# Key-major attention scores: the additive masks on TensorE give way to zeroing the exponentials on GpSimd, with mask set-up and the segment schedule adjusted

A Trainium2 kernel in raw Bass, reviewed for correctness before it was run.

## The reference

~~~python
import numpy as np
import jax
import jax.numpy as jnp
def _softmax(x, axis=-1):
    return jax.nn.softmax(x, axis=axis)
def _gelu(x):
    return jax.nn.gelu(x, approximate=True)
def _silu(x):
    return jax.nn.silu(x)
def _sigmoid(x):
    return jax.nn.sigmoid(x)
def _layernorm(x, axis=-1, eps=1e-05):
    m = jnp.mean(x, axis=axis, keepdims=True)
    v = jnp.var(x, axis=axis, keepdims=True)
    return (x - m) / jnp.sqrt(v + eps)
def _scatter_add(tgt, idx, src, axis=0):
    return tgt.at[idx].add(src)
def _segment_sum(src, seg, n):
    return jax.ops.segment_sum(src, seg, n)
kernel_name = 'mk_decoder_postln_d1_seqx_r4_727fcc'
def setup_inputs(seed: int=0):
    np.random.seed(seed)
    _w = jnp.asarray
    def _rec_inputs():
        import jax
        import jax.numpy as jnp
        _rk = jax.random.key(seed)
        x = -0.0002928 + 1 * jax.random.normal(jax.random.fold_in(_rk, 1), (8, 256, 256), jnp.float32)
        _lenS = 256 - jax.random.randint(jax.random.fold_in(_rk, 7), (8,), 0, max(1, 256 // 4) + 1, jnp.int32)
        _lenS2 = 256 - jax.random.randint(jax.random.fold_in(_rk, 8), (8,), 0, max(1, 256 // 4) + 1, jnp.int32)
        _ctx_1024P = jax.random.normal(jax.random.fold_in(_rk, 11), (8, 16, 256), jnp.float32)
        _ctx_1024c = jax.random.dirichlet(jax.random.fold_in(_rk, 511), 0.3 * jnp.ones((16,), jnp.float32), (8, 256))
        _ctx_1024t = jnp.einsum('bsk,bkd->bsd', _ctx_1024c, _ctx_1024P)
        _ctx_1024t = _ctx_1024t * jax.lax.rsqrt(jnp.mean(jnp.square(_ctx_1024t)) + 1e-12) * 0.953939
        ctx_1024 = -1.39393e-06 + 0.999914 * (_ctx_1024t + 0.3 * jax.random.normal(jax.random.fold_in(_rk, 611), (8, 256, 256), jnp.float32))
        return (x, ctx_1024)
    x, ctx_1024 = _rec_inputs()
    def _L0_attn_setup():
        import jax, jax.numpy as jnp
        import numpy as np
        B, T, D = (2, 512, 256)
        H, W = (16, 64)
        HD = D // H
        key = jax.random.key(seed)
        ks = jax.random.split(key, 5)
        s = 0.02
        return {'x': jax.random.normal(ks[0], (B, T, D), dtype=jnp.float32), 'Wqkv': jax.random.normal(ks[1], (3 * D, D), dtype=jnp.float32) * s, 'bqkv': jax.random.normal(ks[2], (3 * D,), dtype=jnp.float32) * s, 'Wo': jax.random.normal(ks[3], (D, D), dtype=jnp.float32) * s, 'bo': jax.random.normal(ks[4], (D,), dtype=jnp.float32) * s}
    _L0_attn_all = _L0_attn_setup()
    _L0_attn_in = {k: v for k, v in _L0_attn_all.items() if k in ('Wqkv', 'bqkv', 'Wo', 'bo')}
    del _L0_attn_all
    def _L0_xattn_setup():
        import jax, jax.numpy as jnp
        import numpy as np
        NUM_HEADS = 16
        EMBED = 256
        ATTN = 256
        HEAD_DIM = ATTN // NUM_HEADS
        NEG = -2.0 ** 32 + 1.0
        LN_EPS = 1e-05
        def _layer_norm(x, gamma, beta):
            mu = jnp.mean(x, axis=-1, keepdims=True)
            var = jnp.mean(jnp.square(x - mu), axis=-1, keepdims=True)
            return (x - mu) * jax.lax.rsqrt(var + LN_EPS) * gamma + beta
        key = jax.random.key(seed)
        ks = jax.random.split(key, 12)
        B, S = (2, 512)
        scale_in = 1.0 / np.sqrt(EMBED)
        return {'query': jax.random.normal(ks[0], (B, S, EMBED), jnp.float32), 'key': jax.random.normal(ks[1], (B, S, EMBED), jnp.float32), 'value': jax.random.normal(ks[2], (B, S, EMBED), jnp.float32), 'Wq': jax.random.normal(ks[3], (EMBED, ATTN), jnp.float32) * scale_in, 'bq': jnp.zeros((ATTN,), jnp.float32), 'Wk': jax.random.normal(ks[4], (EMBED, ATTN), jnp.float32) * scale_in, 'bk': jnp.zeros((ATTN,), jnp.float32), 'Wv': jax.random.normal(ks[5], (EMBED, ATTN), jnp.float32) * scale_in, 'bv': jnp.zeros((ATTN,), jnp.float32), 'gamma': jnp.ones((ATTN,), jnp.float32), 'beta': jnp.zeros((ATTN,), jnp.float32)}
    _L0_xattn_all = _L0_xattn_setup()
    _L0_xattn_in = {k: v for k, v in _L0_xattn_all.items() if k in ('Wq', 'bq', 'Wk', 'bk', 'Wv', 'bv', 'gamma', 'beta')}
    del _L0_xattn_all
    def _L0_ffn_setup():
        import jax, jax.numpy as jnp
        import numpy as np
        NUM_GROUPS = 2
        EXPERT_CAPACITY = 160
        NUM_SELECTED = 2
        key = jax.random.key(seed)
        k1, k2, k3, k4 = jax.random.split(key, 4)
        B, S, H, E, F = (4, 512, 256, 8, 1024)
        return {'input_emb': jax.random.normal(k1, (B, S, H), dtype=jnp.float32), 'w_router': jax.random.normal(k2, (H, E), dtype=jnp.float32) * 0.02, 'wi': jax.random.normal(k3, (E, H, F), dtype=jnp.float32) * 0.02, 'wo': jax.random.normal(k4, (E, F, H), dtype=jnp.float32) * 0.02}
    _L0_ffn_all = _L0_ffn_setup()
    _L0_ffn_in = {k: v for k, v in _L0_ffn_all.items() if k in ('w_router', 'wi', 'wo')}
    del _L0_ffn_all
    return {'x': x, 'ctx_1024': ctx_1024, 'L0_attn_Wqkv': _L0_attn_in['Wqkv'], 'L0_attn_bqkv': _L0_attn_in['bqkv'], 'L0_attn_Wo': _L0_attn_in['Wo'], 'L0_attn_bo': _L0_attn_in['bo'], 'L0_xattn_Wq': _L0_xattn_in['Wq'], 'L0_xattn_bq': _L0_xattn_in['bq'], 'L0_xattn_Wk': _L0_xattn_in['Wk'], 'L0_xattn_bk': _L0_xattn_in['bk'], 'L0_xattn_Wv': _L0_xattn_in['Wv'], 'L0_xattn_bv': _L0_xattn_in['bv'], 'L0_xattn_gamma': _L0_xattn_in['gamma'], 'L0_xattn_beta': _L0_xattn_in['beta'], 'L0_ffn_w_router': _L0_ffn_in['w_router'], 'L0_ffn_wi': _L0_ffn_in['wi'], 'L0_ffn_wo': _L0_ffn_in['wo']}
def reference(x, ctx_1024, L0_attn_Wqkv, L0_attn_bqkv, L0_attn_Wo, L0_attn_bo, L0_xattn_Wq, L0_xattn_bq, L0_xattn_Wk, L0_xattn_bk, L0_xattn_Wv, L0_xattn_bv, L0_xattn_gamma, L0_xattn_beta, L0_ffn_w_router, L0_ffn_wi, L0_ffn_wo):
    import jax
    import jax.numpy as jnp
    def _L0_attn_ref(x, Wqkv, bqkv, Wo, bo):
        import jax, jax.numpy as jnp
        import numpy as np
        B, T, D = (2, 512, 256)
        H, W = (16, 64)
        HD = D // H
        b, t, d = x.shape
        qkv = x @ Wqkv.T + bqkv
        qkv = qkv.reshape(b, t, 3, H, HD)
        q = jnp.transpose(qkv[:, :, 0], (0, 2, 1, 3))
        k = jnp.transpose(qkv[:, :, 1], (0, 2, 1, 3))
        v = jnp.transpose(qkv[:, :, 2], (0, 2, 1, 3))
        scores = jnp.einsum('bhid,bhjd->bhij', q, k) / jnp.sqrt(jnp.float32(HD))
        i = jnp.arange(t)[:, None]
        j = jnp.arange(t)[None, :]
        mask = (j <= i) & (j >= i - (W - 1))
        scores = jnp.where(mask, scores, -jnp.inf)
        probs = jax.nn.softmax(scores, axis=-1)
        y = jnp.einsum('bhij,bhjd->bhid', probs, v)
        y = jnp.transpose(y, (0, 2, 1, 3)).reshape(b, t, d)
        return y @ Wo.T + bo
    def _L0_xattn_ref(query, key, value, Wq, bq, Wk, bk, Wv, bv, gamma, beta):
        import jax, jax.numpy as jnp
        import numpy as np
        NUM_HEADS = 16
        EMBED = 256
        ATTN = 256
        HEAD_DIM = ATTN // NUM_HEADS
        NEG = -2.0 ** 32 + 1.0
        LN_EPS = 1e-05
        def _layer_norm(x, gamma, beta):
            mu = jnp.mean(x, axis=-1, keepdims=True)
            var = jnp.mean(jnp.square(x - mu), axis=-1, keepdims=True)
            return (x - mu) * jax.lax.rsqrt(var + LN_EPS) * gamma + beta
        B, S, _ = query.shape
        H, D = (NUM_HEADS, HEAD_DIM)
        q = jax.nn.relu(query @ Wq + bq)
        k = jax.nn.relu(key @ Wk + bk)
        v = jax.nn.relu(value @ Wv + bv)
        qh = q.reshape(B, S, H, D)
        kh = k.reshape(B, S, H, D)
        vh = v.reshape(B, S, H, D)
        scores = jnp.einsum('bqhd,bkhd->bhqk', qh, kh) / jnp.sqrt(jnp.float32(D))
        causal = jnp.tril(jnp.ones((S, S), jnp.bool_))
        scores = jnp.where(causal[None, None], scores, jnp.float32(NEG))
        probs = jax.nn.softmax(scores, axis=-1)
        out = jnp.einsum('bhqk,bkhd->bqhd', probs, vh).reshape(B, S, H * D)
        out = out + q
        return _layer_norm(out, gamma, beta)
    def _L0_ffn_ref(input_emb, w_router, wi, wo):
        import jax, jax.numpy as jnp
        import numpy as np
        NUM_GROUPS = 2
        EXPERT_CAPACITY = 160
        NUM_SELECTED = 2
        B, S, H = input_emb.shape
        E = w_router.shape[1]
        G = NUM_GROUPS
        T = B * S // G
        C = EXPERT_CAPACITY
        K = NUM_SELECTED
        x = input_emb.reshape(G, T, H)
        router_logits = jnp.einsum('gth,he->gte', x.astype(jnp.float32), w_router.astype(jnp.float32))
        router_probs = jax.nn.softmax(router_logits, axis=-1)
        gate, idx = jax.lax.top_k(router_probs, K)
        mask = jax.nn.one_hot(idx, E, dtype=jnp.float32)
        mask_kt = jnp.swapaxes(mask, 1, 2).reshape(G, K * T, E)
        pos = jnp.cumsum(mask_kt, axis=1) * mask_kt - 1.0
        pos = jnp.swapaxes(pos.reshape(G, K, T, E), 1, 2)
        disp_k = jax.nn.one_hot(pos, C, dtype=jnp.float32) * mask[..., None]
        dispatch = disp_k.sum(axis=2)
        combine = jnp.einsum('gtk,gtkec->gtec', gate, disp_k)
        expert_in = jnp.einsum('gtec,gth->egch', dispatch, x)
        h = jax.nn.relu(jnp.einsum('egch,ehf->egcf', expert_in, wi))
        expert_out = jnp.einsum('egcf,efh->egch', h, wo)
        y = jnp.einsum('gtec,egch->gth', combine, expert_out)
        return y.reshape(B, S, H)
    x = _layernorm(x + _L0_attn_ref(x, L0_attn_Wqkv, L0_attn_bqkv, L0_attn_Wo, L0_attn_bo), axis=-1)
    x = _layernorm(x + _L0_xattn_ref(x, ctx_1024, ctx_1024, L0_xattn_Wq, L0_xattn_bq, L0_xattn_Wk, L0_xattn_bk, L0_xattn_Wv, L0_xattn_bv, L0_xattn_gamma, L0_xattn_beta), axis=-1)
    x = _layernorm(x + _L0_ffn_ref(x, L0_ffn_w_router, L0_ffn_wi, L0_ffn_wo), axis=-1)
    return x
_drawn_inputs = setup_inputs
def setup_inputs(seed=0):
    import zlib
    import numpy as np
    out = dict(_drawn_inputs(seed))
    spreads = {'L0_xattn_bq': (0.0, 0.1),
     'L0_xattn_bk': (0.0, 2.0),
     'L0_xattn_bv': (0.0, 0.1),
     'L0_xattn_gamma': (1.0, 0.2),
     'L0_xattn_beta': (0.0, 0.1)}
    factors = {'L0_attn_bqkv': 5.039}
    for name, (base, spread) in spreads.items():
        noise = np.random.default_rng([zlib.crc32(name.encode()), seed]).standard_normal(out[name].shape)
        drawn = base * np.exp(spread * noise) if base else spread * noise
        out[name] = jnp.asarray(drawn.astype(out[name].dtype))
    for name, factor in factors.items():
        out[name] = (out[name] * factor).astype(out[name].dtype)
    return out
~~~

## The kernel before

This version passed the check below.

Parts that the change does not touch are left out, as marked.

~~~python
from contextlib import ExitStack
import concourse.bass as bass
from concourse import mybir
F32 = mybir.dt.float32
BF16 = mybir.dt.bfloat16
U32 = mybir.dt.uint32
ALU = mybir.AluOpType
ACT = mybir.ActivationFunctionType
AX = mybir.AxisListType.X
P = 128
B, T, D = 8, 256, 256
H, HD, WIN = 16, 16, 64
C = D // P
HC = H // C
QT = T // P
NT = B * QT
G = H // 4
Q_SLOTS = (0, 1, 0, 1, 2, 0)
K_SLOTS = (0, 0, 1, 1, 0, 2)
SIDE = len(Q_SLOTS) * 16
KR = 6 * HD
MR = 3
KEYS0 = {"s": 192, "c": 256}
JOBS = 3 * G
E, TOPK, CAP, F = 8, 2, 160, 1024
GROUPS = 2
GB = B // GROUPS
GT = NT // GROUPS
SLOTS = GROUPS * CAP
FC = F // P
FULL = SLOTS // P
REST = SLOTS - FULL * P
NG = E * TOPK * GT
BAD = 4096.0
NEG = -3.0e38
EPS = 1e-5
UNITS = [("s", 0), ("s", 1), ("s", 2), ("s", 3), ("c", 0), ("s", 4), ("c", 1), ("s", 5), ("c", 2), ("s", 6), ("c", 3), ("s", 7),
         ("c", 4), ("c", 5), ("c", 6), ("c", 7)]
UNIT_OF = {u: k for k, u in enumerate(UNITS)}
PAIRS = 4
TOK = 3
X1S = 4
def first_slot(k):
    return JOBS * k + (2 if k >= 4 else 0)
def in_order():
    plan = []
    def add(slot, name, k, n=0):
        plan.append((slot, len(plan), name, k, n))
    for k, (layer, b) in enumerate(UNITS):
        n0 = first_slot(k)
        if layer == "s":
            for at, name in ((-26, "LX"), (-19, "QS"), (-18, "SQ"), (-17.5, "KS"), (-16.5, "SK"), (8.5, "VS"), (20, "XB"),
                             (34, "Y2"), (35, "WO"), (36, "R3"), (36.8, "L3")):
                add(n0 + at, name, k)
        else:
            for at, name in ((-26, "LC"), (-19, "KC"), (-18, "CK"), (-11.5, "XC"), (-10.2, "QC"), (-9.2, "SC"), (10, "VC"),
                             (33.3, "FQ"), (34.4, "R1"), (35.2, "L1"), (36.4, "R2"), (37.2, "L2"), (38.5, "XR"), (40, "RT")):
                add(n0 + at, name, k)
        for j in range(JOBS):
            add(n0 + j, "N", k, j)
            add(n0 + 18 + j, "T", k, j)
        add(n0 + 12, "MP", k)
        add(n0 + 13.2, "MT", k)
        for g in range(G):
            add(n0 + 22.2 + 3 * g, "PV", k, g)
        add(n0 + 32.6, "YA", k)
        add(n0 + 32.9, "YB", k)
    for n in range(GROUPS):
        end = first_slot(UNIT_OF[("c", (n + 1) * GB - 1)]) + 41
        for at, name in ((0, "GA"), (1, "GP"), (2, "GC"), (3, "GD")):
            add(end + at, name, n)
    for i in range(2):
        add(first_slot(12 + i) + 30.5, "WL", i)
    return [seg[2:] for seg in sorted(plan)]
PLAN = in_order()
WORK_SEGS = ("QS", "KS", "VS", "KC", "XC", "QC", "VC", "FQ", "XR", "RT", "MT", "YA", "YB", "Y2", "WO", "GP")
WB = 3
WORK_TURN = {seg: (i % WB, i // WB) for i, seg in enumerate(seg for seg in PLAN if seg[0] in WORK_SEGS)}
XB = 6
PAIR_JOBS = [(kind, i, n) for i in range(2) for kind, count in (("h", FC), ("y", FULL + 1)) for n in range(count)]
PER_BANK = [len(PAIR_JOBS[b::XB]) for b in range(XB)]
def expert_turn(job, it):
    kind, i, n = job
    if kind == "x":
        return XB + n, it * 2 + i
    n = PAIR_JOBS.index(job)
    return n % XB, it * PER_BANK[n % XB] + n // XB
def attention_and_experts(nc: bass.Bass, a, out):
    with ExitStack() as ctx:
        def sb(name, shape, dt=F32):
            return ctx.enter_context(nc.sbuf_tensor(name, shape, dt))
        def sem(name):
            return ctx.enter_context(nc.semaphore(name))
        def sems(name, n):
            return [sem(f"{name}{i}") for i in range(n)]
        work = [ctx.enter_context(nc.psum_tensor(f"work{i}", [P, 512], F32)) for i in range(WB)]
        nat = [ctx.enter_context(nc.psum_tensor(f"nat{i}", [P, 512], F32)) for i in range(2)]
        byk = [ctx.enter_context(nc.psum_tensor(f"byk{i}", [P, 512], F32)) for i in range(2)]
        pv = ctx.enter_context(nc.psum_tensor("pv", [P, 512], F32))
        ident = sb("ident", [P, P])
        identb = sb("identb", [P, P], BF16)
        causal_q = sb("causal_q", [P, 1, P], BF16)
        window_q = sb("window_q", [P, 1, P], BF16)
        window_q1 = sb("window_q1", [P, 1, 192], BF16)
        causal_k = sb("causal_k", [P, 1, P], BF16)
        window_k0 = sb("window_k0", [P, 1, 192], BF16)
        window_k1 = sb("window_k1", [P, 1, P], BF16)
        mq0 = {"s": window_q, "c": causal_q}
        mq1 = {"s": window_q1, "c": causal_q}
        mk0 = {"s": window_k0, "c": causal_k}
        mk1 = {"s": window_k1, "c": causal_k}
        ws = sb("ws", [P, C, 3 * D])
        woT = sb("woT", [P, C, D])
        wc = {n: sb(f"w{n}_c", [P, C, D]) for n in "qkv"}
        bias = sb("bias", [P, 4 * C])
        rows = sb("rows", [P, 5, D])
        bv = {"s": rows[:, 0, :], "c": rows[:, 1, :]}
        bo, gamma, beta = (rows[:, i, :] for i in (2, 3, 4))
        wr = sb("wr", [P, C, 8])
        xres = sb("xres", [P, NT, D])
        xT = sb("xT", [P, TOK, C, T])
        cT = sb("cT", [P, TOK, C, T])
        fq = sb("fq", [P, X1S, C, T])
        fk = sb("fk", [P, C, T])
        resq = sb("resq", [P, C, T])
        res_sk = sb("res_sk", [P, C, T])
        resk = sb("resk", [P, C, T])
        parts = {k: sb(f"parts_{k}", [P, 2, 3, C, T], BF16) for k in "qk"}
        PAIR_U = H * T
        arena = sb("arena", [P, PAIRS * PAIR_U])
        stack = {}
        for i in range(PAIRS):
            for n, side in enumerate("qk"):
                at = i * PAIR_U + n * PAIR_U // 2
                stack[side, i] = arena[:, at:at + PAIR_U // 2].bitcast(BF16).rearrange("p (h t) -> p h t", h=H)
        vone = {layer: sb(f"v_{layer}", [P, 2, QT, H, 32]) for layer in "sc"}
        negm = sb("negm", [P, 2, QT, H])
        rm = sb("rm", [P, QT, H])
        mp = sb("mp", [P, 2, QT, P], BF16)
        mT = sb("mT", [MR * H, 2, T], BF16)
        probs = sb("probs", [P, 2, 4, 384])
        yT = sb("yT", [P, G, T])
        rec = sb("rec", [P, QT, H])
# ... lines 144 to 175 left out
        wi, wo, hT, xe, xeT = [], [], [], [], []
        at = 0
        for i in range(2):
            for group, size, lead in ((wi, C * F, C), (wo, FC * D, FC)):
                group.append(arena[:, at:at + size].rearrange("p (c n) -> p c n", c=lead))
                at += size
        for group, size, lead in ((hT, FC * SLOTS, FC), (xe, (FULL + 1) * D, FULL + 1), (xeT, C * SLOTS, C)):
            for i in range(2):
                group.append(arena[:, at:at + size].rearrange("p (c n) -> p c n", c=lead))
                at += size
        assert at <= PAIRS * PAIR_U
        YE = FULL * D + P
        old_tokens = xT[:, :, :, :].rearrange("p s c t -> p (s c t)")
        ye = [old_tokens[:, i * YE:(i + 1) * YE] for i in range(2)]
        got = arena[:, 0:NT * TOPK * D].rearrange("p (n d) -> p n d", d=D)
        old_ctx = cT[:, :, :, :].rearrange("p s c t -> p (s c t)")
        last_stats = old_ctx[:, 0:NT * 6].rearrange("p (t s) -> p t s", s=6)
        last_mv = old_ctx[:, NT * 6:NT * 8].rearrange("p (t s) -> p t s", s=2)
        last_rstd, last_log, last_newton = (old_ctx[:, NT * i:NT * (i + 1)] for i in (8, 9, 10))
        x_dram = nc.dram_tensor("expert_x", [E * SLOTS, D], F32).ap()
        y_dram = nc.dram_tensor("expert_y", [E * SLOTS + 1, D], F32).ap()
        ws_in = sem("ws_in"); bias_in = sem("bias_in"); w_s_v_in = sem("w_s_v_in"); rows_in = sem("rows_in"); w_s_o_in = sem("w_s_o_in")
        wc_in = {n: sem(f"w_c_{n}_in") for n in "qkv"}; wr_in = sem("wr_in"); xres_in = sem("xres_in")
        x_in = sems("x_in", TOK); c_in = sems("c_in", TOK)
        cleared = sem("cleared"); zeros_ready = sem("zeros_ready")
        ident_ready = sem("ident_ready"); masks_ready = sem("masks_ready"); pool_consts = sem("pool_consts"); ones_ready = sem("ones_ready")
        v_ones = sem("v_ones"); eps_ready = sem("eps_ready")
        work_full = sems("work_full", WB); work_free = sems("work_free", WB)
        nat_full = sems("nat_full", 2); nat_free = sems("nat_free", 2)
        byk_full = sems("byk_full", 2); exp_ready = sem("exp_ready")
        pv_full = sem("pv_full"); yT_ready = sem("yT_ready")
        part0 = {side: sem(f"part0_{side}") for side in "qk"}
        split = {side: sem(f"split_{side}") for side in "qk"}
        stacked = {side: sems(f"stacked_{side}", PAIRS) for side in "qk"}
        v_sum = sem("v_sum"); v_ready = sem("v_ready")
        mp_ready = sem("mp_ready"); m_rows = sems("m_rows", 2)
        xb_ready = sem("xb_ready"); ynat_ready = sem("ynat_ready")
        x1_ready = sem("x1_ready"); x1b_ready = sem("x1b_ready"); x2_ready = sem("x2_ready")
        var_ready = {n: sem(f"var_ready_{n}") for n in ("s", "c", "out")}
        lnv_ready = {n: sem(f"lnv_ready_{n}") for n in ("s", "c", "out")}
        rstd_ready = {n: sem(f"rstd_ready_{n}") for n in ("s", "c", "out")}
        dve_seq = sem("dve_seq"); pool_seq = sem("pool_seq")
        routed = sem("routed"); get_ready = sem("get_ready"); diff_ready = sem("diff_ready"); expd_ready = sem("expd_ready")
        choice_ready = sem("choice_ready"); put_done = sem("put_done"); got_sem = sems("got", B // 2)
        wi_in = sems("wi_in", 2); wo_in = sems("wo_in", 2); xe_in = sems("xe_in", 2)
        ex_full = sems("ex_full", XB + C); ex_free = sems("ex_free", XB + C)
        y_stored = sems("y_stored", 2)
        out_ready = sem("out_ready"); out_stored = sem("out_stored")
        def wait(eng, semaphore, value):
            if value > 0:
# ... lines 226 to 235 left out
        def last_t(eng, k):
            eng.wait_ge(byk_full[(JOBS - 1) % 2], (JOBS * k + JOBS - 1) // 2 + 1)
        def walk(handlers):
            for name, k, n in PLAN:
                f = handlers.get(name)
# ... lines 241 to 249 left out
        def _(sp):
            sp.dma_start(ws[:, :, 0:2 * D], a["w_s_qk"]).then_inc(ws_in, 16)
            def LX(k, n, layer, b):
# ... lines 253 to 255 left out
                if b == 0:
                    sp.dma_start(bias[:, :], a["bias"]).then_inc(bias_in, 16)
            def LC(k, n, layer, b):
                if b >= TOK:
                    computed(sp, "VC", UNIT_OF["c", b - TOK])
# ... lines 261 to 311 left out
        def _(pe):
# ... lines 313 to 316 left out
            def transposes(bank, srcs):
                for i, src in enumerate(srcs):
                    last = nc.tensor.transpose(bank[:, i * P:(i + 1) * P], src, ident[:, :])
                return last
            def by_feature(bank, w, m0, tokens):
                for m in range(C):
                    for c in range(C):
                        last = nc.tensor.matmul(bank[:, m * T:(m + 1) * T], w[:, c, m0 + m * P:m0 + (m + 1) * P], tokens[:, c, :],
                                                start=(c == 0), stop=(c == C - 1))
                return last
            def by_token(bank, w, n0, tokens):
                for t in range(QT):
                    for c in range(C):
                        last = nc.tensor.matmul(bank[:, t * D:(t + 1) * D], tokens[:, c, t * P:(t + 1) * P], w[:, c, n0:n0 + D],
                                                start=(c == 0), stop=(c == C - 1))
                return last
            def QS(k, n, layer, b):
                if b == 0:
                    pe.wait_ge(ws_in, 16)
                pe.wait_ge(x_in[b % TOK], 16 * (b // TOK + 1))
                work_job("QS", k, lambda bank: by_feature(bank, ws, 0, xT[:, b % TOK, :, :]))
            def KS(k, n, layer, b):
                work_job("KS", k, lambda bank: by_feature(bank, ws, D, xT[:, b % TOK, :, :]))
            def VS(k, n, layer, b):
                if b == 0:
                    pe.wait_ge(w_s_v_in, 16)
                work_job("VS", k, lambda bank: by_token(bank, ws, 2 * D, xT[:, b % TOK, :, :]))
            def KC(k, n, layer, b):
                if b == 0:
                    pe.wait_ge(wc_in["k"], 16)
                pe.wait_ge(c_in[b % TOK], 16 * (b // TOK + 1))
                work_job("KC", k, lambda bank: by_feature(bank, wc["k"], 0, cT[:, b % TOK, :, :]))
            def VC(k, n, layer, b):
                if b == 0:
                    pe.wait_ge(wc_in["v"], 16)
                work_job("VC", k, lambda bank: by_token(bank, wc["v"], 0, cT[:, b % TOK, :, :]))
            def XC(k, n, layer, b):
                pe.wait_ge(x1_ready, b + 1)
                work_job("XC", k, lambda bank: transposes(
                    bank, [x1[:, b % X1S, t, c * P:(c + 1) * P] for c in range(C) for t in range(QT)]))
            def QC(k, n, layer, b):
                if b == 0:
                    pe.wait_ge(wc_in["q"], 16)
                emptied(pe, "XC", k)
                work_job("QC", k, lambda bank: by_feature(bank, wc["q"], 0, x1_T))
            def bank_scores(bank, mask, heads, w, at, emit_pair):
                mw = mask.shape[2]
                nc.tensor.matmul(bank[:, 0:heads * w].rearrange("p (h t) -> p h t", t=w)[:, :, at:at + mw], identb[:, :],
                                 mask[:, :, :].broadcast_to([P, heads, mw]), start=True, stop=False, skip_group_check=True)
                for i in range(heads):
                    lhsT, rhs = emit_pair(i)
                    last = nc.tensor.matmul(bank[:, i * w:(i + 1) * w], lhsT, rhs, start=False, stop=(i == heads - 1), skip_group_check=True)
                return last
            def N(k, j, layer, b):
                q, ks = stack["q", k % PAIRS], stack["k", k % PAIRS]
                if j == 0:
                    if k == 0:
                        pe.wait_ge(masks_ready, 1)
                    pe.wait_ge(stacked["q"][k % PAIRS], SIDE * (k // PAIRS + 1))
                    pe.wait_ge(stacked["k"][k % PAIRS], SIDE * (k // PAIRS + 1))
                job = JOBS * k + j
                wait(pe, nat_free[job % 2], job // 2)
                g, i = divmod(j, 3)
                bank = nat[job % 2]
                if i == 0:
                    h0 = 4 * g
                    last = bank_scores(bank, mq0[layer], 4, P, 0, lambda h: (q[0:KR, h0 + h, 0:P], ks[0:KR, h0 + h, 0:P]))
                else:
                    h0, w = 4 * g + 2 * (i - 1), KEYS0[layer]
                    last = bank_scores(bank, mq1[layer], 2, w, w - mq1[layer].shape[2],
                                       lambda h: (q[0:KR, h0 + h, P:T], ks[0:KR, h0 + h, T - w:T]))
                last.then_inc(nat_full[job % 2], 1)
            def MT(k, n, layer, b):
                pe.wait_ge(mp_ready, k + 1)
                def emit(bank):
                    o = bank[:, :].bitcast(BF16)
                    for t in range(QT):
                        last = nc.tensor.transpose(o[:, t * P:(t + 1) * P], mp[:, k % 2, t, :], identb[:, :])
                    return last
                work_job("MT", k, emit)
            def T_(k, j, layer, b):
                q, ks = stack["q", k % PAIRS], stack["k", k % PAIRS]
                if j == 0:
                    pe.wait_ge(m_rows[k % 2], 16 * MR * (k // 2 + 1))
                    if k < PAIRS:
                        pe.wait_ge(ones_ready, k + 1)
                job = JOBS * k + j
                wait(pe, exp_ready, job - 1)
                g, i = divmod(j, 3)
                bank = byk[job % 2]
                if i < 2:
                    h0, w = 4 * g + 2 * i, KEYS0[layer]
                    last = bank_scores(bank, mk0[layer], 2, w, 0, lambda h: (ks[0:KR + MR, h0 + h, 0:P], q[0:KR + MR, h0 + h, 0:w]))
                else:
                    h0 = 4 * g
                    last = bank_scores(bank, mk1[layer], 4, P, 0, lambda h: (ks[0:KR + MR, h0 + h, P:T], q[0:KR + MR, h0 + h, P:T]))
                last.then_inc(byk_full[job % 2], 1)
            def PV(k, g, layer, b):
                pe.wait_ge(exp_ready, JOBS * k + 3 * g + 3)
                if g == 0:
                    if layer == "s":
                        emptied(pe, "VS", k)
                    else:
                        pe.wait_ge(v_ready, b + 1)
                if g % 2 == 0:
                    wait(pe, yT_ready, (G * k + g) // 2)
                o = (g % 2) * T
                for kt in range(QT):
                    for j in range(4):
                        cols, src = ((0, KEYS0[layer]), (0, KEYS0[layer])) if kt == 0 else ((P, T), (256, 384))
                        last = nc.tensor.matmul(pv[32 * j:32 * j + 32, o + cols[0]:o + cols[1]], vone[layer][:, b % 2, kt, 4 * g + j, :],
                                                probs[:, g % 2, j, src[0]:src[1]], start=(kt == 0), stop=(kt == QT - 1),
                                                skip_group_check=True)
                last.then_inc(pv_full, 1)
            def Y1(name, t):
                def handle(k, n, layer, b):
                    pe.wait_ge(yT_ready, 2 * (k + 1))
                    work_job(name, k, lambda bank: transposes(bank, [yT[:, g, t * P:(t + 1) * P] for g in range(G)]))
                return handle
            def FQ(k, n, layer, b):
                work_job("FQ", k, lambda bank: transposes(
                    bank, [fq[:, b % X1S, c, t * P:(t + 1) * P] for t in range(QT) for c in range(C)]))
            def Y2(k, n, layer, b):
                pe.wait_ge(ynat_ready, b + 1)
                work_job("Y2", k, lambda bank: transposes(
                    bank, [ynat["s"][:, t, c * P:(c + 1) * P] for c in range(C) for t in range(QT)]))
            def WO(k, n, layer, b):
                if b == 0:
                    pe.wait_ge(w_s_o_in, 16)
                emptied(pe, "Y2", k)
                work_job("WO", k, lambda bank: by_token(bank, woT, 0, yn_T))
            def XR(k, n, layer, b):
                pe.wait_ge(x2_ready, b + 1)
                work_job("XR", k, lambda bank: transposes(
                    bank, [xres[:, b * QT + t, c * P:(c + 1) * P] for c in range(C) for t in range(QT)]))
            def RT(k, n, layer, b):
                if b == 0:
                    pe.wait_ge(wr_in, 16)
                emptied(pe, "XR", k)
                def emit(bank):
                    for t in range(QT):
# ... lines 458 to 529 left out
        def _(act):
# ... lines 531 to 554 left out
            def KS(k, n, layer, b):
                parts_free("k", k)
                biased(parts["k"][:, k % 2, 0, :, :], "KS", k, C, ACT.Identity).then_inc(part0["k"], 1)
            def QC(k, n, layer, b):
                if b >= X1S:
                    computed(act, "FQ", UNIT_OF["c", b - X1S])
                parts_free("q", k)
                biased(parts["q"][:, k % 2, 0, :, :], "QC", k, 2 * C, ACT.Relu).then_inc(part0["q"], 1)
                biased(fq[:, b % X1S, :, :], "QC", k, 2 * C, ACT.Relu).then_inc(released("QC", k), 1)
            def KC(k, n, layer, b):
                parts_free("k", k)
                if b > 0:
                    act.wait_ge(split["k"], UNIT_OF["c", b - 1] + 1)
                biased(parts["k"][:, k % 2, 0, :, :], "KC", k, 3 * C, ACT.Relu).then_inc(part0["k"], 1)
                biased(fk[:, :, :], "KC", k, 3 * C, ACT.Relu).then_inc(released("KC", k), 1)
            def copy_out(name, dst, prior=None):
                def handle(k, n, layer, b):
# ... lines 572 to 576 left out
            def MT(k, n, layer, b):
                bank = computed(act, "MT", k)
                wait(act, m_rows[k % 2], 16 * MR * (k // 2))
                nc.scalar.activation(mT[:, k % 2, :], bank[0:MR * H, :].bitcast(BF16)[:, 0:T], ACT.Copy).then_inc(released("MT", k), 1)
            def T_(k, j, layer, b):
                job = JOBS * k + j
                g, i = divmod(j, 3)
                n0 = KEYS0[layer]
                if i == 0:
                    wait(act, pv_full, G * k + g - 1)
                act.wait_ge(byk_full[job % 2], job // 2 + 1)
                bank = byk[job % 2]
                if i < 2:
                    dst, src = probs[:, g % 2, 2 * i:2 * i + 2, 0:n0], bank[:, 0:2 * n0].rearrange("p (a b) -> p a b", a=2)
                else:
                    dst, src = probs[:, g % 2, :, 256:384], bank[:, :].rearrange("p (a b) -> p a b", a=4)
                nc.scalar.activation(dst, src, ACT.Exp, scale=0.25).then_inc(exp_ready, 1)
            def PV(k, g, layer, b):
                if g % 2 == 0:
                    return
# ... lines 597 to 601 left out
            def rstd_of(norm, number, y, variance, log):
# ... lines 603 to 607 left out
                nc.scalar.activation(y, log, ACT.Exp, scale=-0.5).then_inc(rstd_ready[norm], 1)
            def R1(k, n, layer, b):
                rstd_of("c", 2 * b, rstd["c"][:, :], mv["c"][:, :, 1], lnv["c"][:, :])
            def R2(k, n, layer, b):
                rstd_of("c", 2 * b + 1, rstd["c"][:, :], mv["c"][:, :, 1], lnv["c"][:, :])
            def R3(k, n, layer, b):
                rstd_of("s", b, rstd["s"][:, :], mv["s"][:, :, 1], lnv["s"][:, :])
            def GC(n, _, layer, b):
                act.wait_ge(diff_ready, n + 1)
                nc.scalar.activation(expd[:, n * GT:(n + 1) * GT, :], diff[:, n * GT:(n + 1) * GT, :], ACT.Exp).then_inc(expd_ready, 1)
# ... lines 618 to 647 left out
        def _(dve):
            V = nc.vector
# ... lines 650 to 674 left out
            def SK(k, n, layer, b):
                split_psum("k", "KS", k, b, C, res_sk)
            def SC(k, n, layer, b):
                dve.wait_ge(part0["q"], k + 1)
                emptied(dve, "QC", k)
# ... lines 680 to 692 left out
            def VS(k, n, layer, b):
                v_out("VS", k, layer, b).then_inc(released("VS", k), 1)
            def VC(k, n, layer, b):
                v_out("VC", k, layer, b).then_inc(released("VC", k), 1)
            def N(k, j, layer, b):
                job = JOBS * k + j
# ... lines 699 to 703 left out
                else:
                    w = KEYS0[layer]
                    dst = negm[:, k % 2, 1, 4 * g + 2 * i - 2:4 * g + 2 * i]
                    src = bank[:, 0:2 * w].rearrange("p (h k) -> p h k", h=2)
                V.tensor_reduce(dst, src, AX, ALU.max, negate=True).then_inc(nat_free[job % 2], 1)
            def MP(k, n, layer, b):
                for i in range(2):
                    dve.wait_ge(nat_free[i], JOBS // 2 * (k + 1))
                if k >= 2:
                    computed(dve, "MT", k - 2)
# ... lines 714 to 733 left out
            def Y1(name, t):
# ... lines 735 to 747 left out
                return handle
            def FQ(k, n, layer, b):
                bank = computed(dve, "FQ", k)
                for name in ("YA", "YB"):
                    emptied(dve, name, k)
                for t in range(QT):
# ... lines 754 to 756 left out
                    i = V.tensor_tensor(o, q, y, ALU.add)
                i.then_inc(released("FQ", k), 1)
                emptied(dve, "FQ", k)
                moments("c")
# ... lines 761 to 766 left out
                link(i)
            def L1(k, n, layer, b):
                refine("c", 2 * b)
                dve.wait_ge(x1b_ready, b + 1)
# ... lines 771 to 775 left out
            def scaled(layer, dst_of):
# ... lines 777 to 779 left out
                return i
            def L2(k, n, layer, b):
                refine("c", 2 * b + 1)
                scaled("c", lambda t: xres[:, b * QT + t, :]).then_inc(x2_ready, 1)
            def WO(k, n, layer, b):
                bank = computed(dve, "WO", k)
                dve.wait_ge(xb_ready, b + 1)
                V.tensor_tensor(r["s"][:, :, :], bank[:, :].rearrange("p (t d) -> p t d", t=QT), xres[:, b * QT:(b + 1) * QT, :],
                                ALU.add).then_inc(released("WO", k), 1)
                emptied(dve, "WO", k)
                moments("s")
            def L3(k, n, layer, b):
                refine("s", b)
                scaled("s", lambda t: x1[:, b % X1S, t, :]).then_inc(x1_ready, 1)
            def RT(k, n, layer, b):
                bank = computed(dve, "RT", k)
                V.tensor_copy(logits[:, b * QT:(b + 1) * QT, :], bank[:, 0:QT * 8].rearrange("p (t e) -> p t e", t=QT))\
                    .then_inc(released("RT", k), 1)
            def GA(n, _, layer, b):
                emptied(dve, "RT", UNIT_OF["c", (n + 1) * GB - 1])
# ... lines 800 to 815 left out
                for k in range(TOPK):
                    i = V.scalar_tensor_tensor(out=slot[:, n, k * GT:(k + 1) * GT], in0=idxf[:, tiles, k],
                                               scalar=float(SLOTS), in1=gbase[:, n, k * GT:(k + 1) * GT], op0=ALU.mult, op1=ALU.add)
            def GC(n, _, layer, b):
                bank = computed(dve, "GP", n)
                upto, sums = bank[:, 0:NG], bank[:, NG:2 * NG]
# ... lines 822 to 848 left out
            for e in range(E):
# ... lines 850 to 853 left out
                ex_take(("y", i, 0), it, lambda bank: V.tensor_copy(ye[i][:, 0:D], bank[:, 0:D]))
                ex_take(("y", i, FULL), it, lambda bank: V.tensor_copy(ye[i][:, FULL * D:YE], bank[:, 0:P]))
            def combine(n):
                dve.wait_ge(got_sem[n], 4 * TOPK * 16)
                tiles = range(4 * n, 4 * n + 4)
                for k in range(TOPK):
                    for t in tiles:
                        i = V.scalar_tensor_tensor(out=xres[:, t, :], in0=got[:, t * TOPK + k, :], scalar=gates[:, t, k:k + 1],
                                                   in1=xres[:, t, :], op0=ALU.mult, op1=ALU.add)
                    link(i)
                for t in tiles:
# ... lines 865 to 880 left out
                finish(n - 1)
            finish(B // 2 - 1)
        @block.gpsimd
        def _(pool):
            g_ = nc.gpsimd
            seq = [0]
            def link(ins):
                seq[0] += 1
                ins.then_inc(pool_seq, 1)
                pool.wait_ge(pool_seq, seq[0])
            def keep(m, base, cm, step):
                return g_.affine_select(out=m[:, :, :], in_=m[:, :, :], compare_op=ALU.is_ge, fill=NEG, base=base,
                                        pattern=[[0, 1], [step, m.shape[2]]], channel_multiplier=cm)
            g_.memset(ident[:, :], 0.0)
            g_.memset(identb[:, :], 0.0)
            for m in (causal_q, window_q, window_q1, causal_k, window_k0, window_k1):
                last = g_.memset(m[:, :, :], 0.0)
            link(last)
            g_.affine_select(out=identb[:, :], in_=identb[:, :], compare_op=ALU.not_equal, fill=1.0, base=0,
                             pattern=[[-1, P]], channel_multiplier=1)
            g_.affine_select(out=ident[:, :], in_=ident[:, :], compare_op=ALU.not_equal, fill=1.0, base=0,
                             pattern=[[-1, P]], channel_multiplier=1).then_inc(ident_ready, 1)
            keep(causal_q, 0, 1, -1)
            keep(window_q, 0, 1, -1)
            keep(window_q1, P - WIN, 1, -1)
            keep(causal_k, 0, -1, 1)
            keep(window_k0, 0, -1, 1)
            link(keep(window_k1, 0, -1, 1))
            keep(window_q, WIN - 1, -1, 1)
            keep(window_q1, -1, -1, 1)
            keep(window_k0, WIN - 1, 1, -1)
            keep(window_k1, WIN - 1, 1, -1).then_inc(masks_ready, 1)
            pool.wait_ge(masks_ready, 1)
            for i in range(PAIRS):
                g_.memset(stack["k", i][KR:KR + MR, :, :], 1.0).then_inc(ones_ready, 1)
                pool.wait_ge(ones_ready, i + 1)
            g_.memset(zeros[:, :], 0.0).then_inc(zeros_ready, 1)
            g_.memset(onesb[:, :], 1.0)
            g_.memset(tri[:, :], 1.0)
            g_.memset(goes_on[:, :], 1.0)
            for n in range(GROUPS):
                g_.memset(gbase[:, n, :], float(n * CAP - 1))
            link(g_.iota(iota_e[:, :], [[1, E]], base=0, channel_multiplier=0, allow_small_or_imprecise_dtypes=True))
            link(g_.memset(goes_on[:, :].rearrange("p (a b) -> p a b", b=TOPK * GT)[:, :, 0:1], 0.0))
            g_.affine_select(out=tri[:, :], in_=tri[:, :], compare_op=ALU.is_ge, fill=0.0, base=0,
                             pattern=[[1, P]], channel_multiplier=-1).then_inc(pool_consts, 1)
            def CK(k, n, layer, b):
                pool.wait_ge(part0["k"], k + 1)
                emptied(pool, "KC", k)
                wait(pool, split["k"], k)
                p = [parts["k"][:, k % 2, i, :, :] for i in range(3)]
                link(g_.tensor_tensor(resk[:, :, :], fk[:, :, :], p[0], ALU.subtract))
                link(g_.tensor_copy(p[1], resk[:, :, :]))
                g_.tensor_tensor(p[2], resk[:, :, :], p[1], ALU.subtract).then_inc(split["k"], 1)
            def XB(k, n, layer, b):
                if b == 0:
                    pool.wait_ge(xres_in, 16)
                if b == 0:
                    pool.wait_ge(rows_in, 16)
                x_b = xres[:, b * QT:(b + 1) * QT, :]
                g_.tensor_tensor(x_b, x_b, bo.unsqueeze(1).broadcast_to([P, QT, D]), ALU.add).then_inc(xb_ready, 1)
            def XC(k, n, layer, b):
                pool.wait_ge(x1_ready, b + 1)
                computed(pool, "XC", k)
                x1_b = x1[:, b % X1S, :, :]
                g_.tensor_tensor(x1_b, x1_b, beta.unsqueeze(1).broadcast_to([P, QT, D]), ALU.add).then_inc(x1b_ready, 1)
            def VC(k, n, layer, b):
                emptied(pool, "VC", k)
                v = vone["c"][:, b % 2, :, :, 0:HD]
                g_.tensor_scalar(v, v, 0.0, None, ALU.max).then_inc(v_ready, 1)
            def GC(n, _, layer, b):
                pool.wait_ge(routed, n + 1)
                pool.wait_ge(cleared, 32)
                pool.wait_ge(x2_ready, GB * (n + 1))
                for tile in range(n * GT, (n + 1) * GT):
                    for k in range(TOPK):
                        col = n * (TOPK * GT) + k * GT + tile % GT
                        pool.indirect_dma_start(out=x_dram, out_offset=bass.IndirectOffsetOnAxis(ap=put[:, col:col + 1], axis=0),
                                                in_=xres[:, tile, :], in_offset=None, bounds_check=E * SLOTS - 1, oob_is_err=False)\
                            .then_inc(put_done, 16)
            walk({"CK": CK, "XB": XB, "XC": XC, "VC": VC, "GC": GC})
            pool.wait_ge(get_ready, GROUPS)
            for i in range(2):
                pool.wait_ge(y_stored[i], (E // 2) * 48)
            for tile in range(NT):
                for k in range(TOPK):
                    col = (tile // GT) * (TOPK * GT) + k * GT + tile % GT
                    pool.indirect_dma_start(out=got[:, tile * TOPK + k, :], out_offset=None, in_=y_dram,
                                            in_offset=bass.IndirectOffsetOnAxis(ap=get[:, col:col + 1], axis=0))\
                        .then_inc(got_sem[tile // 4], 16)
def by_partition(a):
    import numpy as np
    n, m = a.shape
    return np.ascontiguousarray(a.reshape(n // P, P, m).transpose(1, 0, 2))
def by_place_in_head(a):
    import numpy as np
    shape = a.shape[:-1]
    return np.ascontiguousarray(np.moveaxis(a.reshape(shape + (HC, C, HD)), (-3, -2, -1), (-1, -3, -2)).reshape(shape + (D,)))
def laid_out(i):
    import numpy as np
# ... lines 981 to 998 left out
def kernel(**inputs):
# ... lines 1000 to 1004 left out
    for name, array in laid_out({name: np.asarray(array) for name, array in inputs.items()}).items():
        arrays[f"in_{name}"] = np.ascontiguousarray(array)
        a[name] = nc.dram_tensor(f"in_{name}", array.shape, mybir.dt.from_np(array.dtype), kind="ExternalInput").ap()
    out = nc.dram_tensor("out", [B, T, D], F32, kind="ExternalOutput").ap()
# ... lines 1009 to 1012 left out
~~~

## The change

The key-major score jobs no longer spend a masking matmul per bank. `bank_products` writes the raw products, ScalarE exponentiates them, and a new GpSimd handler `T_` zeroes the entries outside the causal triangle or the 64-wide window with `affine_select`. PV then waits on a new `probs_ready` semaphore instead of `exp_ready`. The three key-side mask tensors are removed, their set-up is shortened, and several plan offsets move later to leave room for the extra GpSimd stage.

~~~diff
--- before.py
+++ after.py
@@ -49,23 +49,23 @@
     for k, (layer, b) in enumerate(UNITS):
         n0 = first_slot(k)
         if layer == "s":
             for at, name in ((-26, "LX"), (-19, "QS"), (-18, "SQ"), (-17.5, "KS"), (-16.5, "SK"), (8.5, "VS"), (20, "XB"),
-                             (34, "Y2"), (35, "WO"), (36, "R3"), (36.8, "L3")):
+                             (34.4, "Y2"), (35.3, "WO"), (36.2, "R3"), (36.9, "L3")):
                 add(n0 + at, name, k)
         else:
-            for at, name in ((-26, "LC"), (-19, "KC"), (-18, "CK"), (-11.5, "XC"), (-10.2, "QC"), (-9.2, "SC"), (10, "VC"),
-                             (33.3, "FQ"), (34.4, "R1"), (35.2, "L1"), (36.4, "R2"), (37.2, "L2"), (38.5, "XR"), (40, "RT")):
+            for at, name in ((-26, "LC"), (-19, "KC"), (-18, "CK"), (-11, "XC"), (-9.8, "QC"), (-8.9, "SC"), (10, "VC"),
+                             (33.7, "FQ"), (34.7, "R1"), (35.4, "L1"), (36.4, "R2"), (37.2, "L2"), (38.5, "XR"), (40, "RT")):
                 add(n0 + at, name, k)
         for j in range(JOBS):
             add(n0 + j, "N", k, j)
             add(n0 + 18 + j, "T", k, j)
         add(n0 + 12, "MP", k)
         add(n0 + 13.2, "MT", k)
         for g in range(G):
-            add(n0 + 22.2 + 3 * g, "PV", k, g)
-        add(n0 + 32.6, "YA", k)
-        add(n0 + 32.9, "YB", k)
+            add(n0 + 23 + 3 * g, "PV", k, g)
+        add(n0 + 33.1, "YA", k)
+        add(n0 + 33.3, "YB", k)
     for n in range(GROUPS):
         end = first_slot(UNIT_OF[("c", (n + 1) * GB - 1)]) + 41
         for at, name in ((0, "GA"), (1, "GP"), (2, "GC"), (3, "GD")):
             add(end + at, name, n)
@@ -101,15 +101,10 @@
         identb = sb("identb", [P, P], BF16)
         causal_q = sb("causal_q", [P, 1, P], BF16)
         window_q = sb("window_q", [P, 1, P], BF16)
         window_q1 = sb("window_q1", [P, 1, 192], BF16)
-        causal_k = sb("causal_k", [P, 1, P], BF16)
-        window_k0 = sb("window_k0", [P, 1, 192], BF16)
-        window_k1 = sb("window_k1", [P, 1, P], BF16)
         mq0 = {"s": window_q, "c": causal_q}
         mq1 = {"s": window_q1, "c": causal_q}
-        mk0 = {"s": window_k0, "c": causal_k}
-        mk1 = {"s": window_k1, "c": causal_k}
         ws = sb("ws", [P, C, 3 * D])
         woT = sb("woT", [P, C, D])
         wc = {n: sb(f"w{n}_c", [P, C, D]) for n in "qkv"}
         bias = sb("bias", [P, 4 * C])
@@ -201,9 +196,9 @@
         ident_ready = sem("ident_ready"); masks_ready = sem("masks_ready"); pool_consts = sem("pool_consts"); ones_ready = sem("ones_ready")
         v_ones = sem("v_ones"); eps_ready = sem("eps_ready")
         work_full = sems("work_full", WB); work_free = sems("work_free", WB)
         nat_full = sems("nat_full", 2); nat_free = sems("nat_free", 2)
-        byk_full = sems("byk_full", 2); exp_ready = sem("exp_ready")
+        byk_full = sems("byk_full", 2); exp_ready = sem("exp_ready"); probs_ready = sem("probs_ready")
         pv_full = sem("pv_full"); yT_ready = sem("yT_ready")
         part0 = {side: sem(f"part0_{side}") for side in "qk"}
         split = {side: sem(f"split_{side}") for side in "qk"}
         stacked = {side: sems(f"stacked_{side}", PAIRS) for side in "qk"}
@@ -358,8 +353,13 @@
                 if b == 0:
                     pe.wait_ge(wc_in["q"], 16)
                 emptied(pe, "XC", k)
                 work_job("QC", k, lambda bank: by_feature(bank, wc["q"], 0, x1_T))
+            def bank_products(bank, heads, w, emit_pair):
+                for i in range(heads):
+                    lhsT, rhs = emit_pair(i)
+                    last = nc.tensor.matmul(bank[:, i * w:(i + 1) * w], lhsT, rhs, start=True, stop=True, skip_group_check=True)
+                return last
             def bank_scores(bank, mask, heads, w, at, emit_pair):
                 mw = mask.shape[2]
                 nc.tensor.matmul(bank[:, 0:heads * w].rearrange("p (h t) -> p h t", t=w)[:, :, at:at + mw], identb[:, :],
                                  mask[:, :, :].broadcast_to([P, heads, mw]), start=True, stop=False, skip_group_check=True)
@@ -405,15 +405,15 @@
                 g, i = divmod(j, 3)
                 bank = byk[job % 2]
                 if i < 2:
                     h0, w = 4 * g + 2 * i, KEYS0[layer]
-                    last = bank_scores(bank, mk0[layer], 2, w, 0, lambda h: (ks[0:KR + MR, h0 + h, 0:P], q[0:KR + MR, h0 + h, 0:w]))
+                    last = bank_products(bank, 2, w, lambda h: (ks[0:KR + MR, h0 + h, 0:P], q[0:KR + MR, h0 + h, 0:w]))
                 else:
                     h0 = 4 * g
-                    last = bank_scores(bank, mk1[layer], 4, P, 0, lambda h: (ks[0:KR + MR, h0 + h, P:T], q[0:KR + MR, h0 + h, P:T]))
+                    last = bank_products(bank, 4, P, lambda h: (ks[0:KR + MR, h0 + h, P:T], q[0:KR + MR, h0 + h, P:T]))
                 last.then_inc(byk_full[job % 2], 1)
             def PV(k, g, layer, b):
-                pe.wait_ge(exp_ready, JOBS * k + 3 * g + 3)
+                pe.wait_ge(probs_ready, JOBS * k + 3 * g + 3)
                 if g == 0:
                     if layer == "s":
                         emptied(pe, "VS", k)
                     else:
@@ -892,9 +892,9 @@
                 return g_.affine_select(out=m[:, :, :], in_=m[:, :, :], compare_op=ALU.is_ge, fill=NEG, base=base,
                                         pattern=[[0, 1], [step, m.shape[2]]], channel_multiplier=cm)
             g_.memset(ident[:, :], 0.0)
             g_.memset(identb[:, :], 0.0)
-            for m in (causal_q, window_q, window_q1, causal_k, window_k0, window_k1):
+            for m in (causal_q, window_q, window_q1):
                 last = g_.memset(m[:, :, :], 0.0)
             link(last)
             g_.affine_select(out=identb[:, :], in_=identb[:, :], compare_op=ALU.not_equal, fill=1.0, base=0,
                              pattern=[[-1, P]], channel_multiplier=1)
@@ -902,15 +902,10 @@
                              pattern=[[-1, P]], channel_multiplier=1).then_inc(ident_ready, 1)
             keep(causal_q, 0, 1, -1)
             keep(window_q, 0, 1, -1)
             keep(window_q1, P - WIN, 1, -1)
-            keep(causal_k, 0, -1, 1)
-            keep(window_k0, 0, -1, 1)
-            link(keep(window_k1, 0, -1, 1))
-            keep(window_q, WIN - 1, -1, 1)
-            keep(window_q1, -1, -1, 1)
-            keep(window_k0, WIN - 1, 1, -1)
-            keep(window_k1, WIN - 1, 1, -1).then_inc(masks_ready, 1)
+            link(keep(window_q1, -1, -1, 1))
+            keep(window_q, WIN - 1, -1, 1).then_inc(masks_ready, 1)
             pool.wait_ge(masks_ready, 1)
             for i in range(PAIRS):
                 g_.memset(stack["k", i][KR:KR + MR, :, :], 1.0).then_inc(ones_ready, 1)
                 pool.wait_ge(ones_ready, i + 1)
@@ -931,8 +926,22 @@
                 p = [parts["k"][:, k % 2, i, :, :] for i in range(3)]
                 link(g_.tensor_tensor(resk[:, :, :], fk[:, :, :], p[0], ALU.subtract))
                 link(g_.tensor_copy(p[1], resk[:, :, :]))
                 g_.tensor_tensor(p[2], resk[:, :, :], p[1], ALU.subtract).then_inc(split["k"], 1)
+            def T_(k, j, layer, b):
+                g, i = divmod(j, 3)
+                pool.wait_ge(exp_ready, JOBS * k + j + 1)
+                p = probs[:, g % 2, 2 * i:2 * i + 2, 0:KEYS0[layer]] if i < 2 else probs[:, g % 2, :, 256:384]
+                heads = p.shape[1]
+                seen = g_.affine_select(out=p[:, :, 0:P], in_=p[:, :, 0:P], compare_op=ALU.is_ge, fill=0.0, base=0,
+                                        pattern=[[0, heads], [1, P]], channel_multiplier=-1)
+                if layer == "s":
+                    link(seen)
+                    q0 = WIN
+                    cols = p.shape[2] - q0
+                    seen = g_.affine_select(out=p[:, :, q0:], in_=p[:, :, q0:], compare_op=ALU.is_ge, fill=0.0, base=WIN - 1 - q0,
+                                            pattern=[[0, heads], [-1, cols]], channel_multiplier=1)
+                seen.then_inc(probs_ready, 1)
             def XB(k, n, layer, b):
                 if b == 0:
                     pool.wait_ge(xres_in, 16)
                 if b == 0:
@@ -957,9 +966,9 @@
                         col = n * (TOPK * GT) + k * GT + tile % GT
                         pool.indirect_dma_start(out=x_dram, out_offset=bass.IndirectOffsetOnAxis(ap=put[:, col:col + 1], axis=0),
                                                 in_=xres[:, tile, :], in_offset=None, bounds_check=E * SLOTS - 1, oob_is_err=False)\
                             .then_inc(put_done, 16)
-            walk({"CK": CK, "XB": XB, "XC": XC, "VC": VC, "GC": GC})
+            walk({"CK": CK, "XB": XB, "XC": XC, "VC": VC, "T": T_, "GC": GC})
             pool.wait_ge(get_ready, GROUPS)
             for i in range(2):
                 pool.wait_ge(y_stored[i], (E // 2) * 48)
             for tile in range(NT):
~~~

## The check

The check is the build for the chip, then a run in the instruction-level simulator with its race detector on. The run must end, and the outputs must be finite and agree with the reference within bounds. The ways it can end:

A. it passes
B. a data race: two accesses to the same memory (SBUF, PSUM or DRAM) that nothing orders, a PSUM bank conflict among them
C. a semaphore race: a wait that different increments can meet, or an increment or clear that is not ordered with a wait and can change what the wait sees
D. deadlock or hang: instructions wait on each other for ever, whether the build finds the cycle, the simulator stops, or the run times out
E. NaN or inf turns up in an output or on the way
F. wrong values: finite, but they differ from the reference by more than the check allows
G. a read of memory that was never written or still holds another tile's data, or an access out of bounds
H. the build refuses the kernel: no space, an operand or instruction that the hardware rules do not allow, or a check of the builder such as low-precision accumulation
I. the chip stops the program with an error

## The review, before the run

**`probs` hand-off.** ScalarE writes and increments `exp_ready` once per job. GpSimd waits `JOBS * k + j + 1`, edits in place and increments `probs_ready` once per job. PE waits `JOBS * k + 3 * g + 3`. T jobs of consecutive units never interleave (offsets 18..29, stride at least 12), so the counts match job numbers. ScalarE reuses half `g % 2` after `pv_full >= G*k+g-1`, which is PV g-2, and that PV already waited for GpSimd. Safe.

**Two selects for "s".** They overlap in columns 64..127. `link(seen)` separates them, and `seen.then_inc(probs_ready, 1)` sits on the last one. Safe.

**Select geometry.** The causal select keeps t-p >= 0 on the first 128 query columns of every slice, and the third job's queries also start at 128. The window select has t = 64+c, so p-t+63 = p-c-1, which matches `base=WIN - 1 - q0` = -1. It covers 128 columns for the 192-wide slices and 64 for the 128-wide ones. Correct.

**PSUM.** `bank_products` uses `start=True, stop=True` on disjoint columns of one bank. A start clears the written-bits of the bank but not its data, as the Trainium skill's "PSUM — Partial Sum Buffer" states. No product accumulates across heads, and `by_feature` already relies on the same pattern. Bank reuse still waits `exp_ready >= job - 1`. Safe.

**Numerics.** Masked scores now pass through Exp minus the row maximum over visible keys only. Self scores are below a few units. Cross scores differ between keys by perhaps 10 to 20 before the 0.25 scale, far below overflow. The fill then writes an exact zero, so the row sums stay right.

**Deadlock.**
- PV at 23+3g needs GpSimd T jobs at or before 20+3g.
- ScalarE T at 18+3g needs PV g-2 at 17+3g.
- For unit 0, L3 at 36.9 precedes the GpSimd XC of unit 4 at 39.
- GpSimd GC of group 0, at slot 165, blocks only T jobs whose PV starts at 169 or later.
- Work-bank releases keep their order: QS to SQ and KS to SK each span at most two other jobs.

No cycle found.

**Mask set-up, the least trusted place.** The old code applied the first keep to all masks, ended that pass with `link(keep(window_k1, 0, -1, 1))`, and only then began the second keeps. The new order is:

`keep(window_q1, P - WIN, 1, -1)`
`link(keep(window_q1, -1, -1, 1))`
`keep(window_q, WIN - 1, -1, 1).then_inc(masks_ready, 1)`

`keep` is in place: `out=m[:, :, :], in_=m[:, :, :]`. The second select on `window_q1` therefore reads and rewrites all 192 columns that the select just before it writes. No semaphore wait stands between them. The `link` sits on the second select, so it only delays the `window_q` select behind it. The wait from `link(last)` after the memsets is earlier than both.

`window_q` is ordered: its first keep precedes that link and its second follows it. `causal_q` gets only one keep. PE's `masks_ready` wait comes after everything, but it cannot order the two `window_q1` selects against each other.

The Trainium skill's "GPSIMD Engine Reference" says completion does not hold back the next Pool instruction. Its measured hazard concerns partitions of a different core, and here each core rereads its own partitions, so silicon may well give the right bytes. The check, however, has a race detector, and the rest of the kernel treats same-engine dependencies as needing a wait. `CK` links `resk` to its readers on identical partitions, `goes_on` is linked between its two memsets, and the new `T_` links its own two selects. A read-after-write and a write-after-write on `window_q1` are left unordered. A sequential simulation would still give the right mask values, so the expected symptom is a race report rather than wrong numbers.

A 6%, B 85%, C 2%, D 2%, E 1%, F 2%, G 0.5%, H 1%, I 0.5%.

Forecast: B

## The result

The version failed with a data race.

~~~text
RaceCondition: Single-core race (core 0)
READ(window_q1) without proper synchronization with prior op WRITE(window_q1) which is Pool instruction #15, but this READ is only synchronized with Pool instructions through #9.
Prior Instruction I-7151 :  PL TensorScalarAffineSelect out=[dt.bfloat16@window_q1_set:[[192, 128], [1, 192]]] in=[R[Pool_val_-10374682_7152], dt.bfloat16@window_q1_set:[[192, 128], [1, 192]]] base=64 pattern=[[0, 1], [-1, 192]] channel_multiplier=1 compare_op=AluOpType.is_ge fill_value=nan 
Current Instruction I-7154 :  PL TensorScalarAffineSelect out=[dt.bfloat16@window_q1_set:[[192, 128], [1, 192]]] in=[R[Pool_val_-10374682_7155], dt.bfloat16@window_q1_set:[[192, 128], [1, 192]]] base=-1 pattern=[[0, 1], [1, 192]] channel_multiplier=-1 compare_op=AluOpType.is_ge fill_value=nan  update:S[pool_seq]++1
~~~

## The repair

A later version passed the same check. Against the failing version:

~~~diff
--- before.py
+++ after.py
@@ -896,19 +896,19 @@
             for m in (causal_q, window_q, window_q1):
                 last = g_.memset(m[:, :, :], 0.0)
             link(last)
             g_.affine_select(out=identb[:, :], in_=identb[:, :], compare_op=ALU.not_equal, fill=1.0, base=0,
                              pattern=[[-1, P]], channel_multiplier=1)
             g_.affine_select(out=ident[:, :], in_=ident[:, :], compare_op=ALU.not_equal, fill=1.0, base=0,
                              pattern=[[-1, P]], channel_multiplier=1).then_inc(ident_ready, 1)
             keep(causal_q, 0, 1, -1)
             keep(window_q, 0, 1, -1)
-            keep(window_q1, P - WIN, 1, -1)
+            link(keep(window_q1, P - WIN, 1, -1))
             link(keep(window_q1, -1, -1, 1))
             keep(window_q, WIN - 1, -1, 1).then_inc(masks_ready, 1)
             pool.wait_ge(masks_ready, 1)
             for i in range(PAIRS):
                 g_.memset(stack["k", i][KR:KR + MR, :, :], 1.0).then_inc(ones_ready, 1)
                 pool.wait_ge(ones_ready, i + 1)
             g_.memset(zeros[:, :], 0.0).then_inc(zeros_ready, 1)
             g_.memset(onesb[:, :], 1.0)
             g_.memset(tri[:, :], 1.0)
~~~

## Why

**The fault.** `keep` edits a mask in place: `out=m[:, :, :], in_=m[:, :, :]`. The failing version runs it twice in a row on the same mask:

`keep(window_q1, P - WIN, 1, -1)`
`link(keep(window_q1, -1, -1, 1))`

The second select reads all 192 columns that the first one writes. `link` attaches the increment to the instruction passed to it and emits the wait after that instruction. The one shown here therefore sits behind the second select and cannot hold it back.

The nearest earlier wait on GpSimd is the one from `link(last)` after the mask memsets. That wait comes before the first `window_q1` select.

**How the message matches.** The prior instruction has `base=64` and step -1. That is `P - WIN` = 64 with `step` -1, the first select. The current one has `base=-1`, step 1, channel multiplier -1 and `update:S[pool_seq]++1`. That is the second select, the one inside `link`.

The checker says the read is ordered only with Pool instructions through #9, while the write is #15. The order fits the code if the last memset is #9. After it, behind the wait, come five selects: `identb`, `ident`, `causal_q`, `window_q` and `window_q1`. This reading is an inference, because the listing does not show how the checker numbers Pool instructions.

**Why the earlier version passed.** It ran every first keep and ended that pass with `link(keep(window_k1, 0, -1, 1))`. Only then did the second keeps begin. That one wait separated the two passes for `window_q`, `window_q1`, `window_k0` and `window_k1` together. The change removed the `window_k1` line, and the wait between the two passes went with it. The new `link` came one instruction too late for `window_q1`, although it still separates the two selects on `window_q`.

**The repair.** One line changes, to `link(keep(window_q1, P - WIN, 1, -1))`. The first `window_q1` select now increments `pool_seq`, and GpSimd waits for that count before it issues the second. This adds the missing order, so it cures the race and does not merely silence the report. The same wait also follows the first keeps of `causal_q` and `window_q`.

The unchanged `link(keep(window_q1, -1, -1, 1))` no longer seems needed for ordering. The second `window_q` select is already behind the new wait. In the passing earlier version the second `window_q1` select also had no wait of its own, and only the `masks_ready` wait followed. A version with the new `link` and without this older one was not run.

Nothing in the repair touches `bank_products`, the `T_` handler on GpSimd, `probs_ready` or the plan offsets. They passed the check as they stood once the mask race was gone.

**Not settled.** The message prints `fill_value=nan`, while the code passes `NEG`. The log lists a register among the inputs of each select, and nothing shown explains the printed value. The repaired version passes with `NEG` unchanged, so it is not a second fault under this check.

## On a chip

It is not settled whether a chip would go wrong here. The Trainium skill's page "GPSIMD Engine Reference" says that a Pool instruction's completion does not hold back the next one, but the stale reads it measured concern partitions written by a different core, and here each core rereads its own 16 partitions. If a read were stale, `window_q1` would lose one of its two bounds and the maxima for the second half of the window-layer queries would cover extra keys; no run on a chip is shown.

## The review in hindsight

The review forecast B and named the right pair of instructions. The deciding step was to ask what the `link` in the new order covers: "The `link` sits on the second select, so it only delays the `window_q` select behind it." It then went back to the nearest earlier wait, the one after the memsets, and found it ahead of both selects. That fits the checker's report.

It also separated `window_q`, which the moved link does order, from `window_q1`, which it does not. It kept the question of the chip apart from the question of the checker, and expected a race report rather than wrong numbers.

The repaired version passes with the rest of the change untouched. That agrees with the review's verdicts on the `probs` hand-off, the select geometry, the PSUM starts, the numerics and the deadlock search. No real flaw shows.

## What to carry to other kernels

When a change deletes instructions, check whether one of them carried a semaphore increment or wait that other operations relied on; here the removed `window_k1` line held the only barrier between two in-place passes. For a helper that increments and then waits, note that it orders what comes after the wrapped instruction on the waiting engine, never that instruction against the one before it. Two consecutive in-place GpSimd operations on one buffer needed a wait between them in this check, even on the same engine and the same partitions.
